# A change to a kernel

A Trainium2 kernel in Tile. Each change is traced through the code before it is run; then its result is given, and at the end why.

## The inputs

From the reference program:

~~~python
kernel_name = 'mk_hybrid_d2_jaxref_r8_b82ba6'
~~~

The reference program's inputs, by name, type and shape:

~~~text
L0_attn_a_x: float32 [4, 512, 256]
L0_attn_a_wq: float32 [256, 3072]
L0_attn_a_wkv_a: float32 [256, 128]
L0_attn_a_kv_norm_w: float32 [64]
L0_attn_a_wkv_b: float32 [64, 4096]
L0_attn_a_wo: float32 [2048, 256]
L0_attn_b_g_norm: float32 [256]
L0_attn_b_Wq: float32 [256, 2048]
L0_attn_b_Wkv: float32 [256, 256]
L0_attn_b_Wout: float32 [2048, 256]
L0_attn_b_g_out: float32 [256]
L0_ffn_weight: float32 [256, 256]
L0_ffn_scale: float32 [256]
L1_attn_a_Wq: float32 [256, 128]
L1_attn_a_Wk: float32 [256, 128]
L1_attn_a_Wv: float32 [256, 256]
L1_attn_a_Wg: float32 [256, 256]
L1_attn_a_Wgk1: float32 [256, 16]
L1_attn_a_Wgk2: float32 [16, 128]
L1_attn_a_bgk2: float32 [128]
L1_attn_a_norm_w: float32 [16]
L1_attn_a_Wo: float32 [256, 256]
L1_attn_b_lora_start_indices: int32 [4]
L1_attn_b_Wq: float32 [256, 256]
L1_attn_b_Aq: float32 [4, 16, 256]
L1_attn_b_Bq: float32 [4, 256, 16]
L1_attn_b_Wk: float32 [256, 256]
L1_attn_b_Ak: float32 [4, 16, 256]
L1_attn_b_Bk: float32 [4, 256, 16]
L1_attn_b_Wv: float32 [256, 256]
L1_attn_b_Av: float32 [4, 16, 256]
L1_attn_b_Bv: float32 [4, 256, 16]
L1_attn_b_Wo: float32 [256, 256]
L1_attn_b_Ao: float32 [4, 16, 256]
L1_attn_b_Bo: float32 [4, 256, 16]
L1_ffn_workspace: float32 [16, 256]
L1_ffn_compete_w: float32 [16, 256]
L1_ffn_compete_b: float32 [16]
L1_ffn_write_w: float32 [256, 256]
L1_ffn_write_b: float32 [256]
L1_ffn_in_proj_w: float32 [768, 256]
L1_ffn_in_proj_b: float32 [768]
L1_ffn_out_proj_w: float32 [256, 256]
L1_ffn_out_proj_b: float32 [256]
L1_ffn_ig_w: float32 [1, 256]
L1_ffn_ig_b: float32 [1]
L1_ffn_norm_pre_w: float32 [256]
L1_ffn_norm_post_w: float32 [256]
~~~

## The kernel

This version passes the check below. Parts that the changes do not touch are left out, as marked.

~~~python
from contextlib import ExitStack, contextmanager
import numpy as np
import concourse.bass as bass
import concourse.tile as tile
from concourse import mybir
from concourse.masks import make_causal_mask, make_identity
F32 = mybir.dt.float32
I32 = mybir.dt.int32
U32 = mybir.dt.uint32
AF = mybir.ActivationFunctionType
ALU = mybir.AluOpType
AX = mybir.AxisListType
P = 128
B = 4
T = 512
D = 256
NI = T // P
NC = D // P
H = 16
class Model:
    def __init__(self, ctx, tc, a):
        self.ctx, self.tc, self.nc, self.a = ctx, tc, tc.nc, a
        nc = self.nc
        self.cp = ctx.enter_context(tc.tile_pool(name="const", bufs=1))
        self.pp, self.banks = None, {}
        self.small = ctx.enter_context(tc.tile_pool(name="small", bufs=4))
        self.norm = ctx.enter_context(tc.tile_pool(name="norm", bufs=2))
# ... lines 28 to 33 left out
        self.ident = self.cp.tile([P, P], F32, name="ident", tag="ident")
        make_identity(nc, self.ident)
        self.ones = self.cp.tile([P, P], F32, name="ones", tag="ones")
# ... lines 37 to 46 left out
    def load(self, pool, name):
        ap = self.a[name]
        rows, cols = ap.shape
        if rows > P:
            t = pool.tile([P, rows // P, cols], F32, name=f"w_{name}", tag=f"w_{name}")
            self.nc.sync.dma_start(out=t, in_=ap.rearrange("(c p) n -> p c n", p=P))
        else:
            t = pool.tile([rows, cols], F32, name=f"w_{name}", tag=f"w_{name}")
            self.nc.sync.dma_start(out=t, in_=ap)
        return t
    def load_row(self, pool, name, parts):
        ap = self.a[name]
        n = ap.shape[1]
        t = pool.tile([parts, n], F32, name=f"r_{name}", tag=f"r_{name}")
        self.nc.sync.dma_start(out=t, in_=ap.partition_broadcast(parts))
        return t
    def load_col(self, pool, name):
        ap = self.a[name]
        n = ap.shape[1]
        p = min(n, P)
        t = pool.tile([p, n // p], F32, name=f"c_{name}", tag=f"c_{name}")
        self.nc.sync.dma_start(out=t, in_=ap.rearrange("o (c p) -> p (o c)", p=p))
        return t
    @contextmanager
    def psum(self, name, **banks):
        with self.tc.tile_pool(name=name, bufs=1, space=bass.MemoryType.PSUM) as self.pp:
            self.banks = banks
            yield
    def ps(self, tag):
        tag = tag if tag in self.banks else "mm"
        return self.pp.tile([P, 512], F32, name=f"ps_{tag}", tag=tag, bufs=self.banks[tag])
    def evac(self, out, in_, scale=None):
        self.n_evac += 1
        if self.n_evac % 2:
            if scale is None:
                self.nc.vector.tensor_copy(out, in_)
            else:
                self.nc.vector.tensor_scalar_mul(out, in_, scale)
        elif scale is None:
            self.nc.scalar.copy(out, in_)
        else:
            self.nc.scalar.mul(out, in_, scale)
    def rsqrt(self, out, in_, scale, eps):
        p = in_.shape[0]
        self.nc.scalar.activation(out, in_, AF.Sqrt, bias=self.eps[eps][:p], scale=scale)
        self.nc.vector.reciprocal(out, out)
    def layernorm(self, dst, src, logs=False):
        nc = self.nc
        st = self.small.tile([P, NI, 6], F32, name="ln_st", tag="ln_st")
        mv = self.small.tile([P, NI, 2], F32, name="ln_mv", tag="ln_mv")
        for i in range(NI):
            nc.vector.bn_stats(out=st[:, i, :], in_=src[:, i, :])
            nc.vector.bn_aggr(out=mv[:, i, :], in_=st[:, i, :])
        rstd = self.small.tile([P, NI], F32, name="ln_rstd", tag="ln_rstd")
        if logs:
            self.rpow(rstd, mv[:, :, 1], 1.0, 1e-5, self.tmps())
        else:
            self.rsqrt(rstd, mv[:, :, 1], 1.0, 1e-5)
        for i in range(NI):
            nc.vector.tensor_scalar(
                dst[:, i, :], src[:, i, :], mv[:, i, 0:1], rstd[:, i : i + 1],
                op0=ALU.subtract, op1=ALU.mult,
            )
    def feature_major(self, dst, src, gain=None):
        nc = self.nc
        for c in range(NC):
            pt = self.ps("tr")
            for i in range(NI):
                nc.tensor.transpose(pt[:, i * P : (i + 1) * P], src[:, i, c * P : (c + 1) * P], self.ident)
            if gain is None:
                self.evac(dst[:, c, :], pt)
            else:
                nc.vector.tensor_scalar_mul(dst[:, c, :], pt, gain[:, c : c + 1])
    def normed(self, b):
        xn = self.norm.tile([P, NI, D], F32, name="xn", tag="xn")
        xt = self.norm.tile([P, NC, T], F32, name="xt", tag="xt")
# ... lines 123 to 125 left out
    def mm(self, out, pairs):
        n = len(pairs)
        for k, (l, r) in enumerate(pairs):
            self.nc.tensor.matmul(out, lhsT=l, rhs=r, start=k == 0, stop=k == n - 1)
    def two(self):
        return self.pp.tile([P, 2, T], F32, name="ps_two", tag="two", bufs=self.banks["two"])
    SWAP = [(m + 16) % 32 for m in range(32)]
    def mla(self):
        nc, tc = self.nc, self.tc
        scale = (128 + 64) ** -0.5
        R = 64
        NG = H // 2
        with tc.tile_pool(name="mla_w", bufs=1) as wp, tc.tile_pool(name="mla_2", bufs=2) as p2, self.psum(
            "ps_mla", two=3, acc=2
        ):
# ... lines 141 to 183 left out
                    s.xt = self.norm.tile([P, NC, T], F32, name="xt", tag="xt")
# ... lines 185 to 193 left out
                    pk = self.ps("acc")
# ... lines 195 to 199 left out
                    s.kv = p2.tile([P, NI, 2, R], F32, name="kv", tag="kv")
# ... lines 201 to 210 left out
                    pa = self.ps("acc")
# ... lines 212 to 215 left out
                    pt = self.ps("acc")
# ... lines 217 to 276 left out
                po = self.ps("acc")
# ... lines 278 to 285 left out
                py = self.ps("acc")
# ... lines 287 to 290 left out
            with tc.manual_schedule(engines={mybir.EngineType.PE}):
# ... lines 292 to 299 left out
                for n in range(len(steps) + LAG + 4):
                    if n < len(steps):
                        b, g, i = steps[n]
                        prs[n] = scores(b, g, i)
                        if i == 0:
                            nb, ng = (b, g + 1) if g + 1 < NG else (b + 1, 0)
# ... lines 306 to 321 left out
    def ffn(self):
# ... lines 323 to 325 left out
        with tc.tile_pool(name="ffn", bufs=2) as p2:
            for b in range(B):
                xt = self.normed(b)
                y = p2.tile([P, NI, D], F32, name="fy", tag="fy")
                ss = self.small.tile([P, NI], F32, name="f_ss", tag="f_ss")
                for i in range(NI):
                    py = self.ps("mm")
                    self.mm(py[:, :D], [(xt[:, c, i * P : (i + 1) * P], w[:, c, :]) for c in range(NC)])
                    nc.vector.tensor_tensor(y[:, i, :], py[:, :D], s, op=ALU.mult)
                    sq = p2.tile([P, D], F32, name="fsq", tag="fsq")
# ... lines 336 to 365 left out
    def rpow(self, out, in_, mul, eps, tmp):
        nc = self.nc
        a, t = tmp
        nc.vector.tensor_scalar(a, in_, mul, eps, op0=ALU.mult, op1=ALU.add)
        nc.scalar.activation(out, a, AF.Ln)
        nc.scalar.activation(out, out, AF.Exp, scale=-0.5)
        nc.vector.tensor_tensor(t, a, out, op=ALU.mult)
        nc.vector.scalar_tensor_tensor(t, t, -0.5, out, op0=ALU.mult, op1=ALU.mult)
        nc.vector.scalar_tensor_tensor(out, t, 1.5, out, op0=ALU.add, op1=ALU.mult)
    def tmps(self):
        return [self.small.tile([P, NI], F32, name=f"rp{k}", tag=f"rp{k}") for k in range(2)]
    def cos(self, w):
        nc, tc = self.nc, self.tc
        wq, wkv, wo, spread = (w[n] for n in ("wq", "wkv", "wo", "spread"))
        NB = H // 4
        with tc.tile_pool(name="cos_2", bufs=2) as p2, self.psum("ps_cos", two=3, acc=2):
            def normed(b):
                xn = self.norm.tile([P, NI, D], F32, name="xn", tag="xn")
                xt = self.norm.tile([P, NC, T], F32, name="xt", tag="xt")
# ... lines 385 to 392 left out
            def keys(xt):
# ... lines 394 to 404 left out
                sq = p2.tile([P, NI, P], F32, name="cksq", tag="cksq", bufs=1)
# ... lines 406 to 413 left out
                pt = self.ps("acc")
# ... lines 415 to 422 left out
            bs = [Batch(n) for n in range(B * NB)]
            seq = {}
            def project(t, pair):
# ... lines 426 to 428 left out
                xt = seq[t.b]["xt"]
                pq = self.two()
# ... lines 431 to 433 left out
                sq = t.sq[pair] = p2.tile([P, 2, T], F32, name="csq", tag="csq")
# ... lines 435 to 437 left out
                pr = self.ps("acc")
# ... lines 439 to 441 left out
            def spread_rows(r, dst):
                for pair in range(2):
                    pb = self.two()
# ... lines 445 to 456 left out
            def scores(t, k, pair):
# ... lines 458 to 463 left out
                sc = self.two()
# ... lines 465 to 468 left out
            def values(t, k):
                po = self.ps("acc")
# ... lines 471 to 480 left out
            def output(ts):
                b = ts[0].b
                y = p2.tile([P, NI, D], F32, name="cy", tag="cy", bufs=1)
                for i in range(NI):
                    py = self.ps("acc")
# ... lines 486 to 534 left out
        nc.vector.tensor_scalar_mul(w["wq"], w["wq"], 8.0 ** -0.5)
        w["wz"] = wp.tile([P, NC, P], F32, name="gla_wz", tag="gla_wz")
        for c in range(NC):
            pz = self.ps("mm")
# ... lines 539 to 541 left out
    def gla(self, w):
        nc, tc = self.nc, self.tc
        wq, wk, wz, wv, wg, wo, bg, nw = (w[n] for n in ("wq", "wk", "wz", "wv", "wg", "wo", "bg", "nw"))
        rep = w["rep"].rearrange("p (k n) -> p k n", k=2)
        summ = w["sum"].rearrange("p (k n) -> p k n", k=2)
        DV, NB = 16, 4
        with tc.tile_pool(name="gla_2", bufs=2) as p2:
# ... lines 549 to 553 left out
            def prepare(b, part):
                s = seqs[b]
                if part == 0:
                    xn = self.norm.tile([P, NI, D], F32, name="xn", tag="xn")
                    s.xt = self.norm.tile([P, NC, T], F32, name="xt", tag="xt")
# ... lines 559 to 567 left out
                    pz = self.ps("mm")
# ... lines 569 to 578 left out
                elif part == 2:
                    pv = self.two()
# ... lines 581 to 584 left out
                elif part == 3:
                    pq = self.two()
# ... lines 587 to 590 left out
            def gate(b):
                s = seqs[b]
                pg = self.two()
# ... lines 594 to 598 left out
            def states(b, n):
# ... lines 600 to 610 left out
                for pv in pvs:
                    kv = p2.tile([P, 2, T], F32, name="gkv", tag="gkv")
                    nc.vector.tensor_tensor(kv, pv, k, op=ALU.mult)
                    st = p2.tile([P, 2, T], F32, name="gs", tag="gs", bufs=3)
# ... lines 615 to 618 left out
                    sq = p2.tile([P, 2, T], F32, name="gqs", tag="gqs", bufs=4)
# ... lines 620 to 622 left out
            def reads(b, n, qs):
# ... lines 624 to 627 left out
                    s.po.append(self.ps("acc"))
                for r in range(4):
                    nc.tensor.matmul(
                        s.po[c][r * 32 : (r + 1) * 32, :], lhsT=summ[:, odd, :], rhs=qs[r // 2][:, r % 2, :],
                        start=odd == 0, stop=odd == 1,
                    )
                if odd:
                    if c == 0:
                        s.sq = p2.tile([P, NC, T], F32, name="gsq", tag="gsq")
                        s.o = p2.tile([P, NC, T], F32, name="go", tag="go")
                    nc.scalar.activation(s.sq[:, c, :], s.po[c], AF.Square)
                    nc.scalar.activation(s.o[:, c, :], s.po[c], AF.Copy)
            def output(b, part):
                s = seqs[b]
                if part == 0:
                    pr = self.ps("mm")
                    self.mm(pr, [(w["heads"], s.sq[:, c, :]) for c in range(NC)])
                    s.rs = p2.tile([P, T], F32, name="grs", tag="grs", bufs=1)
                    a, t = [p2.tile([P, T], F32, name=f"grp{k}", tag=f"grp{k}", bufs=1) for k in range(2)]
                    nc.vector.tensor_scalar(a, pr, 1.0 / DV, 1e-5, op0=ALU.mult, op1=ALU.add)
                    nc.scalar.activation(s.rs, a, AF.Ln)
                    nc.scalar.activation(s.rs, s.rs, AF.Exp, scale=-0.5)
                    nc.gpsimd.tensor_tensor(t, a, s.rs, op=ALU.mult)
                    nc.gpsimd.tensor_tensor(t, t, s.rs, op=ALU.mult)
                    nc.gpsimd.tensor_scalar(t, t, -0.5, 1.5, op0=ALU.mult, op1=ALU.add)
                    nc.gpsimd.tensor_tensor(s.rs, s.rs, t, op=ALU.mult)
                    for c in range(NC):
                        nc.vector.scalar_tensor_tensor(
                            s.o[:, c, :], s.o[:, c, :], nw[:, c : c + 1], s.rs, op0=ALU.mult, op1=ALU.mult
                        )
                    nc.gpsimd.tensor_tensor(s.o, s.o, s.g, op=ALU.mult)
                else:
                    self.project_add(b, s.o, wo, tag="mm")
            nc.scalar.preload_act_table_set("natural_log_exp_and_others")
            with tc.manual_schedule(engines={mybir.EngineType.PE}):
# ... lines 663 to 673 left out
                                prepare(b + 1, part)
                    if b and m == 1:
                        output(b - 1, 0)
                    if b and m == 2:
                        output(b - 1, 1)
                    if held:
                        reads(*held)
                    held = (b, m, qs) if b < B else None
    def project_add(self, b, ot, wo, tag="acc"):
        for i in range(NI):
            py = self.ps(tag)
            cols = slice(i * P, (i + 1) * P)
            self.mm(py[:, :D], [(ot[:, c, cols], wo[:, c, :]) for c in range(NC)])
# ... lines 687 to 897 stand in the diff
        st = wp.tile([P, 4], I32, name="lo_st", tag="lo_st")
        nc.sync.dma_start(out=st, in_=self.a["lo_starts"].partition_broadcast(P))
        w = {n: self.load(wp, f"lo_{n}") for n in ("aqk", "bqk", "wqk", "avo", "bvo", "wvo", "lidx")}
        w["cos"], w["sin"] = self.load(wp, "rope16_c"), self.load(wp, "rope16_s")
        stf = wp.tile([P, 4], F32, name="lo_stf", tag="lo_stf")
        nc.vector.tensor_copy(stf, st)
        cnt = wp.tile([P, B], F32, name="lo_cnt", tag="lo_cnt")
        for b in range(B):
            le = wp.tile([P, 4], F32, name=f"lo_le{b}", tag=f"lo_le{b}")
            nc.vector.tensor_scalar(le, stf, float(b), None, op0=ALU.is_le)
            nc.vector.tensor_reduce(cnt[:, b : b + 1], le, axis=AX.X, op=ALU.add)
        nc.vector.tensor_scalar(cnt, cnt, 1.0, 0.0, op0=ALU.subtract, op1=ALU.max)
        w["lm"] = lm = wp.tile([P, B], F32, name="lo_lm", tag="lo_lm")
        nc.vector.tensor_scalar(lm, cnt, 3.0, w["lidx"], op0=ALU.min, op1=ALU.is_equal)
        return w
    def lora(self, w):
# ... lines 914 to 916 left out
        with tc.tile_pool(name="lora_1", bufs=1) as p1, tc.tile_pool(name="lora_2", bufs=2) as p2, self.psum(
            "ps_lora", two=2, mm=3, acc=1
        ):
            wide, vv, nmt = [], [], []
            for s in range(2):
                t = p1.tile([P, 2, H, 32], F32, name=f"lo_wide{s}", tag=f"lo_wide{s}")
                nc.gpsimd.memset(t, 0.0)
                nc.gpsimd.memset(t[:, 1, :, ONE : ONE + 1], 1.0)
                wide.append(t)
                t = p1.tile([P, NI, H, 32], F32, name=f"lo_v{s}", tag=f"lo_v{s}")
                nc.gpsimd.memset(t, 0.0)
                nc.gpsimd.memset(t[:, :, :, ONE : ONE + 1], 1.0)
                vv.append(t)
                t = p1.tile([P, NI, P], F32, name=f"lo_nm{s}", tag=f"lo_nm{s}")
                nc.gpsimd.memset(t, 0.0)
                nmt.append(t)
            def adapted(b, n, base):
                am = p2.tile([P, D], F32, name=f"lo_am{n}", tag=f"lo_am{n}")
                nc.vector.tensor_scalar_mul(am, w[f"a{n}"], lm[:, b : b + 1])
                wb = p2.tile([P, NC, 512], F32, name=f"lo_w{n}b", tag=f"lo_w{n}b")
                for c in range(NC):
                    pw = self.ps("mm")
                    self.mm(pw, [(am[:, c * P : (c + 1) * P], w[f"b{n}"])])
                    nc.vector.tensor_tensor(wb[:, c, :], w[f"w{n}"][:, c, :], pw, op=ALU.add)
                return wb
            for b in range(B):
                wqk, wvo = adapted(b, "qk", None), adapted(b, "vo", None)
                xt = self.normed(b)
                v = vv[b % 2]
                qkt = [p2.tile([P, G, T], F32, name=f"lo_t{n}", tag=f"lo_t{n}") for n in range(2)]
                for i in range(NI):
                    cols = slice(i * P, (i + 1) * P)
                    pv = self.ps("mm")
                    self.mm(pv[:, :D], [(xt[:, c, cols], wvo[:, c, :D]) for c in range(NC)])
                    self.evac(v[:, i, :, :DK], pv[:, :D].rearrange("p (h d) -> p h d", d=DK))
                    pq = self.ps("mm")
# ... lines 953 to 964 left out
                        pt = self.ps("mm")
# ... lines 966 to 973 left out
                qt, kt = qkt
                on = p2.tile([P, NI, H, DK], F32, name="lo_on", tag="lo_on", bufs=1)
                def maxima(g):
                    nm = nmt[g % 2]
                    for i in range(NI):
                        n = (i + 1) * P
                        for pair in range(2):
                            sc = self.two()
# ... lines 982 to 988 left out
                            at = nm[:, i, pair * 64 : pair * 64 + 64].rearrange("p (k d) -> p k d", d=32)
# ... lines 990 to 992 left out
                    pt = self.ps("mm")
# ... lines 994 to 998 left out
                def weights(g, qm):
                    exs = []
                    for j in range(NI):
# ... lines 1002 to 1004 left out
                        for pair in range(2):
                            sc = self.two()
# ... lines 1007 to 1009 left out
                            hs = slice(pair * 2, pair * 2 + 2)
                            nc.scalar.activation(ex[:, hs, :], sc[:, :, :n], AF.Exp)
# ... lines 1012 to 1016 left out
                def values(g, ex):
                    po = self.ps("acc")
                    for j in range(NI):
                        for k in range(4):
                            nc.tensor.matmul(
                                po[k * 32 : (k + 1) * 32, j * P :], lhsT=v[:, j, g * 4 + k, :],
# ... lines 1023 to 1025 left out
                    self.evac(og, po)
                    pt = self.ps("mm")
                    for i in range(NI):
                        nc.tensor.transpose(pt[:, i * P : (i + 1) * P], og[:, i * P : (i + 1) * P], self.ident)
                    pt = pt.rearrange("p (i h d) -> p i h d", i=NI, h=4)
                    rd = self.small.tile([P, NI, 4], F32, name="lo_rd", tag="lo_rd")
                    nc.vector.reciprocal(rd, pt[:, :, :, ONE])
                    nc.vector.tensor_tensor(
                        on[:, :, g * 4 : (g + 1) * 4, :], pt[:, :, :, :DK],
                        rd.unsqueeze(3).to_broadcast([P, NI, 4, DK]), op=ALU.mult,
# ... lines 1036 to 1042 left out
                ot = p2.tile([P, NC, T], F32, name="lo_ot", tag="lo_ot", bufs=1)
                self.feature_major(ot, on.rearrange("p i h d -> p i (h d)"))
# ... lines 1045 to 1050 left out
def emit(tc, aps):
    with ExitStack() as ctx:
        m = Model(ctx, tc, aps)
        four = dict(mm=2, tr=2, sc=2, acc=2)
        m.mla()
        with tc.tile_pool(name="cos_w", bufs=1) as wp:
            cos = m.cos_load(wp)
            with m.psum("ps_first", **four):
                m.ffn()
            m.cos(cos)
        with tc.tile_pool(name="late_w", bufs=1) as wp:
            ws, lora = m.ws_load(wp), m.lora_load(wp)
            with m.psum("ps_mid", two=2, acc=2, mm=2):
                with tc.tile_pool(name="gla_w", bufs=1) as gp:
# ... lines 1065 to 1074 stand in the diff
    f = {k: np.asarray(v) for k, v in inp.items()}
    def row(name):
        return f[name].reshape(1, -1)
    d = {"x": f["L0_attn_a_x"].reshape(B * T, D)}
    g = {k[len("L0_attn_a_") :]: v for k, v in f.items() if k.startswith("L0_attn_a_")}
    wq = g["wq"].reshape(D, H, 192)
    d["mla_wqn"] = wq[:, :, :128].transpose(2, 1, 0).reshape(128, H * D)
    def turned(m):
        return m.reshape(D, -1, 2, 16, 2).transpose(0, 1, 2, 4, 3).reshape(D, -1)
    d["mla_wqa"] = turned(wq[:, :, 128:])
    d["mla_wkv"] = g["wkv_a"][:, :64]
    d["mla_kpa"] = np.tile(turned(g["wkv_a"][:, 64:]), 2)
    d["mla_nw"] = np.tile(row("L0_attn_a_kv_norm_w"), 2)
    wkvb = g["wkv_b"].reshape(64, H, 256)
    d["mla_wkb"] = wkvb[:, :, :128].transpose(2, 1, 0).reshape(128, H * 64)
    d["mla_wvb"] = wkvb[:, :, 128:].transpose(2, 1, 0).reshape(128, H * 64)
    d["mla_wo"] = g["wo"]
    f32 = np.float32
    pos = np.arange(T, dtype=f32)
    inv = f32(1.0) / f32(10000.0) ** (np.arange(0, 64, 2, dtype=f32) / f32(64))
    ang = (pos[:, None] * inv.astype(f32)).T
    c, s = np.cos(ang).astype(f32), np.sin(ang).astype(f32)
    d["rope64_c"] = np.concatenate([c[:16], c[:16], c[16:], c[16:]] * 2)
    d["rope64_s"] = np.concatenate([s[:16], -s[:16], s[16:], -s[16:]] * 2)
    inv = f32(10000.0) ** (-np.arange(0, 16, 2, dtype=f32) / f32(16))
    ang = pos[:, None] * inv.astype(f32)
    d["rope16_c"] = np.cos(ang).astype(f32)
    d["rope16_s"] = np.sin(ang).astype(f32)
# ... lines 1103 to 1110 left out
    turn = np.arange(D).reshape(H, 16).T.reshape(-1)
# ... lines 1112 to 1115 left out
    d["gla_nw"] = np.repeat(g["norm_w"], H).reshape(1, -1)
    eye = np.eye(H, dtype=f32)
    two = np.eye(2, dtype=f32)
    d["gla_rep"] = np.tile(np.einsum("ij,hg->ihjg", two, eye).reshape(32, 2, H, 1), (4, 1, 1, 8)).reshape(P, -1)
    d["gla_sum"] = np.tile(np.einsum("ij,hg->hijg", two, eye)[:, None], (1, 8, 1, 1, 1)).reshape(P, -1)
    d["gla_heads"] = np.tile(eye, (8, 8))
    g = {k[len("L1_attn_b_") :]: v for k, v in f.items() if k.startswith("L1_attn_b_")}
    low = {n: g[f"A{n}"].reshape(64, D) for n in "qkvo"}
    up = {n: g[f"B{n}"].transpose(0, 2, 1).reshape(64, D) for n in "qkvo"}
    def halves(m):
        return m.reshape(-1, H, 8, 2).transpose(0, 3, 1, 2).reshape(-1, D)
    d["lo_starts"] = g["lora_start_indices"].reshape(1, 4)
    zero = np.zeros((64, D), f32)
    d["lo_wqk"] = np.concatenate([halves(g["Wq"].T), halves(g["Wk"].T)], axis=1)
    d["lo_aqk"] = np.concatenate([low["q"], low["k"]])
    d["lo_bqk"] = np.block([[halves(up["q"]), zero], [zero, halves(up["k"])]])
    d["lo_wvo"] = np.concatenate([g["Wv"].T, g["Wo"].T], axis=1)
    d["lo_avo"] = np.concatenate([low["v"], low["o"]])
# ... lines 1134 to 1152 stand in the diff
    nc = bacc.Bacc("TRN2", target_bir_lowering=False, num_devices=1)
    aps = {
        n: nc.dram_tensor(f"in_{n}", v.shape, mybir.dt.from_np(v.dtype), kind="ExternalInput").ap()
        for n, v in arrays.items()
    }
    aps["out"] = nc.dram_tensor("out_x", (B * T, D), F32, kind="ExternalOutput").ap()
    with tile.TileContext(nc) as tc:
        emit(tc, aps)
    return nc
def kernel(**inputs):
    from concourse.bass_utils import run_bass_kernel_spmd
    arrays = layout(inputs)
    nc = build(arrays)
    r = run_bass_kernel_spmd(nc, [{f"in_{n}": v for n, v in arrays.items()}], core_ids=[0])
    return r.results[0]["out_x"].reshape(B, T, D)
~~~

## The check

Each version is built for the chip and then run in the instruction-level simulator with its race detector on. The run must end, and the outputs must be finite and agree with the reference within bounds. A version can fail by a data race, a semaphore race, a deadlock, NaN or inf, wrong values, a read of memory that it has not written, or a refusal by the build. The simulator fills memory that was never written with NaN and refuses most reads of bytes that still belong to an earlier tile. Tile gives a tile its slot at its first write; tiles of one tag take their slots in the order in which the code first writes them, while other ready work may be reordered; a deadlock over slots is found when the kernel is built.

## Change 1, to the kernel above

~~~diff
--- before.py
+++ after.py
@@ -687,211 +687,235 @@
             self.nc.vector.tensor_tensor(self.x[b][:, i, :], self.x[b][:, i, :], py[:, :D], op=ALU.add)
     def ws_load(self, pool):
         nc = self.nc
-        w = {n: self.load(pool, f"ws_{n}") for n in ("cw", "ww", "wq", "wk", "wv", "wo", "hm")}
-        w |= {n: self.load_row(pool, f"ws_{n}", 64) for n in ("wb", "bv")}
-        w |= {n: self.load_row(pool, f"ws_{n}", P) for n in ("ob", "post")}
-        w |= {n: self.load_col(pool, f"ws_{n}") for n in ("pre", "cb", "bq", "bk")}
+        w = {n: self.load(pool, f"ws_{n}") for n in ("cw", "ww", "wq", "wk", "wv", "wo")}
+        w |= {n: self.load_row(pool, f"ws_{n}", P) for n in ("wb", "ob", "post")}
+        w |= {n: self.load_col(pool, f"ws_{n}") for n in ("pre", "cb", "bq", "bkv")}
         w["slots"] = self.load(pool, "ws_slots")
         for c in range(NC):
             nc.vector.tensor_scalar_mul(w["cw"][:, c, :], w["cw"][:, c, :], w["pre"][:, c : c + 1])
-        w["iota"] = pool.tile([64, T], F32, name="ws_iota", tag="ws_iota")
+        nc.vector.tensor_tensor(w["slots"], w["slots"], w["wb"], op=ALU.add)
+        nc.vector.tensor_scalar_mul(w["ob"], w["ob"], 0.25)
+        w["iota"] = pool.tile([P, T], F32, name="ws_iota", tag="ws_iota")
         nc.gpsimd.iota(
             w["iota"], pattern=[[1, T]], base=0, channel_multiplier=0, allow_small_or_imprecise_dtypes=True
         )
-        w["kk"] = pool.tile([P, NC, B, 32], F32, name="ws_kk", tag="ws_kk")
-        nc.vector.memset(w["kk"], 0.0)
+        w["at"] = []
+        for k in range(2):
+            t = pool.tile([P, NI, 4, 32], F32, name=f"ws_at{k}", tag=f"ws_at{k}")
+            nc.gpsimd.memset(t, 0.0)
+            w["at"].append(t)
         return w
+    def ws_group(self, w, bs, p1, p2):
+        nc = self.nc
+        nb, R, S = len(bs), 32 * len(bs), 16
+        g0 = bs[0]
+        one = w["slots"][:R]
+        tile = lambda shape, name: p1.tile(shape, F32, name=f"ws_{name}{g0}", tag=f"ws_{name}{g0}")
+        xf = [tile([P, NI, D], f"xf{k}") for k in range(nb)]
+        xt = [tile([P, NC, T], f"xt{k}") for k in range(nb)]
+        rms = tile([P, nb, NI], "rms")
+        for k, b in enumerate(bs):
+            self.layernorm(xf[k], self.x[b], True)
+        slots = w["slots"]
+        yield
+        for rnd in range(2):
+            sq = []
+            for k in range(nb):
+                pt = self.two()
+                for c in range(NC):
+                    for i in range(NI):
+                        nc.tensor.transpose(
+                            pt[:, c, i * P : (i + 1) * P], xf[k][:, i, c * P : (c + 1) * P], self.ident
+                        )
+                nc.vector.tensor_copy(xt[k], pt)
+                s = p2.tile([P, NC, T], F32, name="ws_sq", tag="ws_sq")
+                nc.scalar.activation(s, pt, AF.Square)
+                sq.append(s)
+            yield
+            pl, pn = self.ps("acc"), self.ps("acc")
+            for po, lhs, rhs in ((pn, None, sq), (pl, w["cw"], xt)):
+                for c in range(NC):
+                    for k in range(nb):
+                        nc.tensor.matmul(
+                            po[k * 32 : (k + 1) * 32, :], lhsT=self.ones[:, :32] if lhs is None else lhs[:, c, :],
+                            rhs=rhs[k][:, c, :], start=c == 0, stop=c == NC - 1,
+                        )
+            ls, a, t = (tile([R, T], n) for n in ("ls", "ra", "rt"))
+            self.rpow(ls, pn[:R, :], 1.0 / D, 1e-6, (a, t))
+            nc.vector.tensor_tensor(ls, ls, pl[:R, :], op=ALU.mult)
+            nc.vector.tensor_scalar_add(ls, ls, w["cb"][:R])
+            top = tile([R, 8], "top")
+            nc.vector.max(out=top, in_=ls)
+            idx = p1.tile([R, 8], U32, name=f"ws_idx{g0}", tag=f"ws_idx{g0}")
+            nc.vector.max_index(out=idx, in_max=top, in_values=ls)
+            idf, wt, nm, sm = tile([R, 8], "idf"), tile([R, 4], "wt"), tile([R, 1], "nm"), tile([R, 1], "sm")
+            nc.vector.tensor_scalar_mul(nm, top[:, 0:1], -1.0)
+            nc.scalar.activation(wt, top[:, 0:4], AF.Exp, bias=nm, accum_out=sm)
+            nc.vector.tensor_copy(idf, idx)
+            nc.vector.reciprocal(sm, sm)
+            nc.vector.tensor_scalar_mul(wt, wt, sm)
+            sel = [p2.tile([R, T], F32, name=f"ws_sel{k}", tag=f"ws_sel{k}", bufs=1) for k in range(4)]
+            for k in range(4):
+                nc.vector.tensor_scalar(
+                    sel[k], w["iota"][:R], idf[:, k : k + 1], wt[:, k : k + 1], op0=ALU.is_equal, op1=ALU.mult
+                )
+                if k == 1:
+                    nc.gpsimd.tensor_tensor(sel[0], sel[0], sel[1], op=ALU.add)
+            nc.vector.tensor_tensor(sel[2], sel[2], sel[3], op=ALU.add)
+            nc.vector.tensor_tensor(sel[0], sel[0], sel[2], op=ALU.add)
+            yield
+            pt = self.ps("acc")
+            for i in range(NI):
+                nc.tensor.transpose(
+                    pt[:, i * R : (i + 1) * R], sel[0][:, i * P : (i + 1) * P], self.ident[:R, :R]
+                )
+            selt = tile([P, NI, R], "selt")
+            nc.scalar.copy(selt, pt[:, : NI * R].rearrange("p (i s) -> p i s", s=R))
+            yield
+            pg = self.ps("acc")
+            for i in range(NI):
+                for k in range(nb):
+                    nc.tensor.matmul(
+                        pg[k * 32 : (k + 1) * 32, :D], lhsT=selt[:, i, k * 32 : (k + 1) * 32], rhs=xf[k][:, i, :],
+                        start=i == 0, stop=i == NI - 1,
+                    )
+            got = tile([R, D], "got")
+            nc.vector.tensor_copy(got, pg[:R, :D])
+            def turned(src, name):
+                pt = self.ps("acc")
+                for c in range(NC):
+                    nc.tensor.transpose(pt[:, c * R : (c + 1) * R], src[:, c * P : (c + 1) * P], self.ident[:R, :R])
+                dst = tile([P, NC, R], name)
+                nc.scalar.copy(dst, pt[:, : NC * R].rearrange("p (c s) -> p c s", s=R))
+                return dst
+            yield
+            gt = turned(got, "gt")
+            yield
+            pw = self.ps("acc")
+            self.mm(pw[:R, :D], [(gt[:, c, :], w["ww"][:, c, :]) for c in range(NC)])
+            new = tile([R, D], f"new{rnd}")
+            nc.vector.tensor_tensor(new, pw[:R, :D], slots[:R], op=ALU.add)
+            r1 = tile([R, 1], "r1")
+            junk = tile([R, D], "junk")
+            nc.scalar.activation(junk, new, AF.Square, accum_out=r1)
+            self.rpow(r1, r1, 1.0 / D, 1e-6, (tile([R, 1], "r1a"), tile([R, 1], "r1t")))
+            nc.vector.scalar_tensor_tensor(new, new, r1, w["post"][:R], op0=ALU.mult, op1=ALU.mult)
+            yield
+            st = turned(new, "st")
+            if rnd == 0:
+                slots = tile([R, D], "slotb")
+                nc.gpsimd.tensor_tensor(slots, new, w["wb"][:R], op=ALU.add)
+            yield
+            pk = self.ps("acc")
+            for n, wn in enumerate(("wk", "wv")):
+                for e in range(NC):
+                    at = (n * NC + e) * R
+                    self.mm(
+                        pk[:, at : at + R], [(w[wn][:, c, e * P : (e + 1) * P], st[:, c, :]) for c in range(NC)]
+                    )
+            kv = tile([P, 2 * NC, R], "kv")
+            nc.vector.tensor_tensor(
+                kv, pk[:, : 4 * R].rearrange("p (n s) -> p n s", s=R),
+                w["bkv"].unsqueeze(2).to_broadcast([P, 2 * NC, R]), op=ALU.add,
+            )
+            yield
+            pf, pb = self.two(), self.two()
+            for h in range(4):
+                m, e = h % 2, h // 2
+                r = slice(m * 64, m * 64 + 64)
+                for c in range(NC):
+                    at = (e * NC + c) * R
+                    nc.tensor.matmul(
+                        pf[:, m, at : at + R], lhsT=w["wq"][r, e, c * P : (c + 1) * P], rhs=kv[r, e, :],
+                        start=True, stop=True,
+                    )
+                nc.tensor.matmul(
+                    pb[:1, m, e * R : (e + 1) * R], lhsT=w["bq"][r, e : e + 1], rhs=kv[r, e, :],
+                    start=True, stop=True,
+                )
+            wqk = tile([P, 2, 2, NC, nb, 32], "wqk")
+            nc.scalar.copy(wqk.rearrange("p m e c b s -> p m (e c b s)"), pf[:, :, : 2 * NC * R])
+            cst = tile([1, 2, 2, nb, 32], "cst")
+            nc.vector.tensor_copy(cst.rearrange("p m e b s -> p m (e b s)"), pb[:1, :, : 2 * R])
+            yield
+            pv = self.two()
+            for k in range(nb):
+                for h in range(4):
+                    m, e = h % 2, h // 2
+                    r, at = slice(m * 64, m * 64 + 64), (m * 2 + e) * 32
+                    nc.tensor.matmul(
+                        pv[at : at + 32, k // 2, k % 2 * D : (k % 2 + 1) * D],
+                        lhsT=kv[r, NC + e, k * 32 : (k + 1) * 32], rhs=w["wo"][r, e, :], start=True, stop=True,
+                    )
+            vo = tile([P, nb, D], "vo")
+            nc.vector.tensor_tensor(
+                vo, pv.rearrange("p a (k d) -> p (a k) d", d=D)[:, :nb, :],
+                w["ob"].unsqueeze(1).to_broadcast([P, nb, D]), op=ALU.add,
+            )
+            yield
+            ats = []
+            for k in range(nb):
+                ps = self.ps("acc")
+                for i in range(NI):
+                    cols = slice(i * P, (i + 1) * P)
+                    self.mm(
+                        ps[:, cols].rearrange("p (m e s) -> p m e s", m=2, e=2),
+                        [(xt[k][:, c, cols], wqk[:, :, :, c, k, :]) for c in range(NC)]
+                        + [(self.ones[:1, :], cst[:, :, :, k, :])],
+                    )
+                s3 = ps.rearrange("p (g s) -> p g s", s=32)[:, :, :S]
+                mx = p2.tile([P, NI * 4], F32, name="ws_mx", tag="ws_mx")
+                nc.vector.tensor_reduce(mx, s3, axis=AX.X, op=ALU.max)
+                full = w["at"][k % 2].rearrange("p i h s -> p (i h) s")
+                at = full[:, :, :S]
+                nc.vector.tensor_tensor(at, s3, mx.unsqueeze(2).to_broadcast([P, NI * 4, S]), op=ALU.subtract)
+                nc.scalar.activation(at, at, AF.Exp, scale=1.0 / 8)
+                nc.vector.tensor_reduce(mx, at, axis=AX.X, op=ALU.add)
+                nc.vector.reciprocal(mx, mx)
+                nc.gpsimd.tensor_tensor(at, at, mx.unsqueeze(2).to_broadcast([P, NI * 4, S]), op=ALU.mult)
+                ats.append(w["at"][k % 2])
+                yield
+            atts = []
+            for k in range(nb):
+                pt = self.ps("acc")
+                for i in range(NI):
+                    nc.tensor.transpose(
+                        pt[:, i * P : (i + 1) * P], ats[k][:, i, :, :].rearrange("p h s -> p (h s)"), self.ident
+                    )
+                att = p2.tile([P, T], F32, name="ws_att", tag="ws_att")
+                nc.scalar.copy(att, pt)
+                atts.append(att)
+                yield
+            for k in range(nb):
+                py = self.two().rearrange("p a (i d) -> p (a i) d", d=D)
+                for i in range(NI):
+                    self.mm(py[:, i, :], [(atts[k][:, i * P : (i + 1) * P], vo[:, k, :])])
+                nc.vector.tensor_tensor(xf[k], xf[k], py, op=ALU.add)
+                for i in range(NI):
+                    junk2 = p2.tile([P, D], F32, name="ws_junk2", tag="ws_junk2")
+                    nc.scalar.activation(junk2, xf[k][:, i, :], AF.Square, accum_out=rms[:, k, i : i + 1])
+                self.rpow(rms[:, k, :], rms[:, k, :], 1.0 / D, 1e-6, self.tmps())
+                for i in range(NI):
+                    nc.vector.scalar_tensor_tensor(
+                        xf[k][:, i, :], xf[k][:, i, :], rms[:, k, i : i + 1], w["post"], op0=ALU.mult, op1=ALU.mult
+                    )
+                if rnd == 1:
+                    nc.gpsimd.tensor_tensor(self.x[bs[k]], self.x[bs[k]], xf[k], op=ALU.add)
+                yield
     def ws(self, w):
         nc, tc = self.nc, self.tc
-        S = 16
         with tc.tile_pool(name="ws_1", bufs=1) as p1, tc.tile_pool(name="ws_2", bufs=2) as p2:
-            xf = [p1.tile([P, NI, D], F32, name=f"xf{b}", tag=f"xf{b}") for b in range(B)]
-            xt = [p1.tile([P, NC, T], F32, name=f"xft{b}", tag=f"xft{b}") for b in range(B)]
-            rs = p1.tile([P, B, NI], F32, name="ws_rs", tag="ws_rs")
-            def rms_stats():
-                for b in range(B):
-                    for i in range(NI):
-                        sq = p2.tile([P, D], F32, name="ws_sq", tag="ws_sq")
-                        nc.scalar.activation(sq, xf[b][:, i, :], AF.Square, accum_out=rs[:, b, i : i + 1])
-                self.rsqrt(rs, rs, 1.0 / D, 1e-6)
-            for b in range(B):
-                self.layernorm(xf[b], self.x[b])
-            slots = w["slots"]
-            for rnd in range(2):
-                rms_stats()
-                pl = self.ps("acc")
-                lg = p1.tile([P, NI, B, S], F32, name="ws_lg", tag="ws_lg")
-                for b in range(B):
-                    self.feature_major(xt[b], xf[b])
-                    for i in range(NI):
-                        at = (i * B + b) * S
-                        self.mm(
-                            pl[:, at : at + S],
-                            [(xt[b][:, c, i * P : (i + 1) * P], w["cw"][:, c, :]) for c in range(NC)],
-                        )
-                nc.vector.tensor_tensor(
-                    lg,
-                    pl[:, : NI * B * S].rearrange("p (i b s) -> p i b s", i=NI, b=B),
-                    rs.rearrange("p b i -> p i b").unsqueeze(3).to_broadcast([P, NI, B, S]),
-                    op=ALU.mult,
-                )
-                pt = self.ps("tr")
-                for i in range(NI):
-                    nc.tensor.matmul(
-                        pt[:64, i * P : (i + 1) * P], lhsT=lg[:, i, :, :].rearrange("p b s -> p (b s)"),
-                        rhs=self.ident, start=True, stop=True,
-                    )
-                ls = p1.tile([64, T], F32, name="ws_ls", tag="ws_ls")
-                nc.vector.tensor_scalar_add(ls, pt[:64, :], w["cb"])
-                top = p1.tile([64, 8], F32, name="ws_top", tag="ws_top")
-                nc.vector.max(out=top, in_=ls)
-                idx = p1.tile([64, 8], U32, name="ws_idx", tag="ws_idx")
-                nc.vector.max_index(out=idx, in_max=top, in_values=ls)
-                idf = p1.tile([64, 8], F32, name="ws_idf", tag="ws_idf")
-                nc.vector.tensor_copy(idf, idx)
-                nm = p1.tile([64, 1], F32, name="ws_nm", tag="ws_nm")
-                nc.vector.tensor_scalar_mul(nm, top[:, 0:1], -1.0)
-                wt = p1.tile([64, 4], F32, name="ws_wt", tag="ws_wt")
-                sm = p1.tile([64, 1], F32, name="ws_sm", tag="ws_sm")
-                nc.scalar.activation(wt, top[:, 0:4], AF.Exp, bias=nm, accum_out=sm)
-                nc.vector.reciprocal(sm, sm)
-                nc.vector.tensor_scalar_mul(wt, wt, sm)
-                sel = p1.tile([64, T], F32, name="ws_sel", tag="ws_sel")
-                for k in range(4):
-                    one = sel if k == 0 else p2.tile([64, T], F32, name="ws_one", tag="ws_one")
-                    nc.vector.tensor_scalar(
-                        one, w["iota"], idf[:, k : k + 1], wt[:, k : k + 1],
-                        op0=ALU.is_equal, op1=ALU.mult,
-                    )
-                    if k:
-                        nc.gpsimd.tensor_tensor(sel, sel, one, op=ALU.add)
-                pt = self.ps("tr")
-                for i in range(NI):
-                    nc.tensor.transpose(
-                        pt[:, i * 64 : (i + 1) * 64], sel[:, i * P : (i + 1) * P], self.ident[:64, :64]
-                    )
-                selt = p1.tile([P, NI, 64], F32, name="ws_selt", tag="ws_selt")
-                nc.vector.tensor_copy(selt, pt[:, : NI * 64].rearrange("p (i s) -> p i s", s=64))
-                pg = self.ps("mm")
-                for c in range(NC):
-                    for b in range(B):
-                        at = c * 64 + b * S
-                        self.mm(
-                            pg[:, at : at + S],
-                            [
-                                (xf[b][:, i, c * P : (c + 1) * P], selt[:, i, b * S : (b + 1) * S])
-                                for i in range(NI)
-                            ],
-                        )
-                got = p1.tile([P, NC, 64], F32, name="ws_got", tag="ws_got")
-                nc.vector.tensor_copy(got, pg[:, :P].rearrange("p (c s) -> p c s", s=64))
-                pw = self.ps("mm")
-                self.mm(pw[:64, :D], [(got[:, c, :], w["ww"][:, c, :]) for c in range(NC)])
-                new = p2.tile([64, D], F32, name="ws_new", tag="ws_new")
-                nc.vector.tensor_tensor(new, pw[:64, :D], w["wb"], op=ALU.add)
-                nc.vector.tensor_tensor(new, new, slots, op=ALU.add)
-                sq = p2.tile([P, D], F32, name="ws_sq", tag="ws_sq")
-                r1 = p1.tile([64, 1], F32, name="ws_r1", tag="ws_r1")
-                nc.scalar.activation(sq[:64], new, AF.Square, accum_out=r1)
-                self.rsqrt(r1, r1, 1.0 / D, 1e-6)
-                nc.vector.scalar_tensor_tensor(new, new, r1, w["post"][:64], op0=ALU.mult, op1=ALU.mult)
-                slots = new
-                pt = self.ps("tr")
-                for c in range(NC):
-                    nc.tensor.transpose(
-                        pt[:, c * 64 : (c + 1) * 64], slots[:, c * P : (c + 1) * P], self.ident[:64, :64]
-                    )
-                st = p1.tile([P, NC, 64], F32, name="ws_st", tag="ws_st")
-                nc.vector.tensor_copy(st, pt[:, :P].rearrange("p (c s) -> p c s", s=64))
-                sr = p1.tile([P, NC, B, 4, S], F32, name="ws_sr", tag="ws_sr")
-                for c in range(NC):
-                    nc.gpsimd.tensor_copy(
-                        sr[:, c, :, :, :],
-                        st[:, c, :].rearrange("p (b s) -> p b s", b=B).unsqueeze(2).to_broadcast([P, B, 4, S]),
-                    )
-                pk = self.ps("mm")
-                for ec in range(NC):
-                    self.mm(
-                        pk[:, ec * 64 : (ec + 1) * 64],
-                        [(w["wk"][:, c, ec * P : (ec + 1) * P], st[:, c, :]) for c in range(NC)],
-                    )
-                for ec in range(NC):
-                    for half in range(2):
-                        r = slice(half * 64, half * 64 + 64)
-                        nc.vector.tensor_scalar_add(
-                            w["kk"][r, ec, :, half * S : (half + 1) * S],
-                            pk[r, ec * 64 : (ec + 1) * 64].rearrange("p (b s) -> p b s", b=B),
-                            w["bk"][r, ec : ec + 1],
-                        )
-                vv = p1.tile([64, B, D], F32, name="ws_vv", tag="ws_vv")
-                for b in range(B):
-                    pv = self.ps("mm")
-                    self.mm(
-                        pv[:64, :D],
-                        [(sr[:, c, b, :, :].rearrange("p h s -> p (h s)"), w["wv"][:, c, :]) for c in range(NC)],
-                    )
-                    nc.vector.tensor_tensor(vv[:, b, :], pv[:64, :D], w["bv"], op=ALU.add)
-                    nc.gpsimd.tensor_tensor(vv[:, b, :], vv[:, b, :], w["hm"], op=ALU.mult)
-                for b in range(B):
-                    qt = p2.tile([P, NC, T], F32, name="ws_qt", tag="ws_qt")
-                    for ec in range(NC):
-                        pq = self.ps("mm")
-                        self.mm(
-                            pq, [(w["wq"][:, c, ec * P : (ec + 1) * P], xt[b][:, c, :]) for c in range(NC)]
-                        )
-                        nc.scalar.activation(qt[:, ec, :], pq, AF.Identity, bias=w["bq"][:, ec : ec + 1])
-                    psc = self.ps("sc")
-                    for i in range(NI):
-                        for ec in range(NC):
-                            at = i * 64 + ec * 32
-                            self.mm(
-                                psc[:, at : at + 32],
-                                [(qt[:, ec, i * P : (i + 1) * P], w["kk"][:, ec, b, :])],
-                            )
-                    s3 = psc[:, : NI * 64].rearrange("p (g s) -> p g s", s=S)
-                    mx = p2.tile([P, NI * 4], F32, name="ws_mx", tag="ws_mx")
-                    nc.vector.tensor_reduce(mx, s3, axis=AX.X, op=ALU.max)
-                    at_ = p2.tile([P, NI * 4, S], F32, name="ws_at", tag="ws_at")
-                    nc.vector.tensor_tensor(
-                        at_, s3, mx.unsqueeze(2).to_broadcast([P, NI * 4, S]), op=ALU.subtract
-                    )
-                    nc.scalar.activation(at_, at_, AF.Exp, scale=1.0 / 8)
-                    nc.vector.tensor_reduce(mx, at_, axis=AX.X, op=ALU.add)
-                    nc.vector.reciprocal(mx, mx)
-                    nc.vector.tensor_tensor(
-                        at_, at_, mx.unsqueeze(2).to_broadcast([P, NI * 4, S]), op=ALU.mult
-                    )
-                    pt = self.ps("tr")
-                    for i in range(NI):
-                        nc.tensor.matmul(
-                            pt[:64, i * P : (i + 1) * P],
-                            lhsT=at_[:, i * 4 : (i + 1) * 4, :].rearrange("p h s -> p (h s)"),
-                            rhs=self.ident, start=True, stop=True,
-                        )
-                    att = p2.tile([64, T], F32, name="ws_att", tag="ws_att")
-                    nc.vector.tensor_copy(att, pt[:64, :])
-                    ct = p2.tile([P, NC, T], F32, name="ws_ct", tag="ws_ct")
-                    for ec in range(NC):
-                        pc = self.ps("sc")
-                        self.mm(pc, [(vv[:, b, ec * P : (ec + 1) * P], att)])
-                        self.evac(ct[:, ec, :], pc)
-                    for i in range(NI):
-                        py = self.ps("acc")
-                        self.mm(
-                            py[:, :D],
-                            [(ct[:, ec, i * P : (i + 1) * P], w["wo"][:, ec, :]) for ec in range(NC)],
-                        )
-                        nc.vector.tensor_tensor(xf[b][:, i, :], xf[b][:, i, :], py[:, :D], op=ALU.add)
-                        nc.gpsimd.tensor_tensor(xf[b][:, i, :], xf[b][:, i, :], w["ob"], op=ALU.add)
-                rms_stats()
-                for b in range(B):
-                    for i in range(NI):
-                        nc.vector.scalar_tensor_tensor(
-                            xf[b][:, i, :], xf[b][:, i, :], rs[:, b, i : i + 1], w["post"],
-                            op0=ALU.mult, op1=ALU.mult,
-                        )
-            for b in range(B):
-                nc.vector.tensor_tensor(self.x[b], self.x[b], xf[b], op=ALU.add)
+            nc.scalar.preload_act_table_set("natural_log_exp_and_others")
+            with tc.manual_schedule(engines={mybir.EngineType.PE}):
+                self.merge([self.ws_group(w, (0, 1), p1, p2), self.ws_group(w, (2, 3), p1, p2)], 8)
+    @staticmethod
+    def merge(gens, late):
+        n, left = 0, dict(enumerate(gens))
+        while left:
+            for k in list(left):
+                if n >= k * late and next(left[k], left) is left:
+                    del left[k]
+            n += 1
     ONE = 16
     def lora_load(self, wp):
         nc = self.nc
@@ -1065,10 +1089,10 @@
                     gla = m.gla_load(gp)
                     m.ffn()
                     m.gla(gla)
-            with m.psum("ps_ws", **four):
+            with m.psum("ps_ws", two=2, acc=4):
                 m.ws(ws)
             m.lora(lora)
-            with m.psum("ps_last", **four):
+            with m.psum("ps_last", two=2, acc=4):
                 m.ws(ws)
         m.store()
 def layout(inp):
@@ -1134,19 +1158,19 @@
     d["lo_bvo"] = np.block([[up["v"], zero], [zero, up["o"]]])
     d["lo_lidx"] = np.tile(np.repeat(np.arange(4, dtype=f32), 16), 2).reshape(P, 1)
     g = {k[len("L1_ffn_") :]: v for k, v in f.items() if k.startswith("L1_ffn_")}
-    d["ws_slots"] = np.tile(g["workspace"], (B, 1))
-    d["ws_cw"] = g["compete_w"].T
-    d["ws_cb"] = np.tile(g["compete_b"], B).reshape(1, 64)
+    w_in, b_in = g["in_proj_w"], g["in_proj_b"]
+    d["ws_slots"] = np.tile(np.pad(g["workspace"], ((0, 16), (0, 0))), (B, 1))
+    d["ws_cw"] = np.pad(g["compete_w"].T, ((0, 0), (0, 16)))
+    d["ws_cb"] = np.tile(np.pad(g["compete_b"], (0, 16)), B).reshape(1, P)
     d["ws_ww"] = g["write_w"].T
     d["ws_wb"] = row("L1_ffn_write_b")
-    for n, k in enumerate("qkv"):
-        d[f"ws_w{k}"] = g["in_proj_w"][n * D : (n + 1) * D].T
-        d[f"ws_b{k}"] = g["in_proj_b"][n * D : (n + 1) * D].reshape(1, D)
+    d["ws_wq"], d["ws_bq"] = w_in[:D], b_in[:D].reshape(1, D)
+    d["ws_wk"], d["ws_wv"] = w_in[D : 2 * D].T, w_in[2 * D :].T
+    d["ws_bkv"] = b_in[D:].reshape(1, 2 * D)
     d["ws_wo"] = g["out_proj_w"].T
     d["ws_ob"] = row("L1_ffn_out_proj_b")
     d["ws_pre"] = row("L1_ffn_norm_pre_w")
     d["ws_post"] = row("L1_ffn_norm_post_w")
-    d["ws_hm"] = np.kron(np.eye(4, dtype=f32), np.ones((16, 64), f32))
     return {k: np.ascontiguousarray(v) for k, v in d.items()}
 def build(arrays):
     import concourse.bacc as bacc
~~~

### Trace

1. Hunks in order.
- `ws_load`: drops `hm`, `bv`, `bk`, `kk`; widens `wb` and `iota` to 128 partitions; adds `bkv`. It folds `wb` into `slots`, scales `ob` by 0.25, and adds two zeroed `at` tiles.
- `ws_group`: a generator for two batches, with p1 tags suffixed by `g0`, shared p2 tags, and PSUM tags `two` and `acc`.
- `ws` and `merge`: PE under manual schedule, with the second generator eight steps late.
- `emit`: `ps_ws` and `ps_last` become `two=2, acc=4`.
- `layout`: slots padded 16 to 32, `wq` untransposed, `bkv` joined.

2. Banks and names. `two` is [P,2,512] fp32, two banks, so 2*2+4 = 8 banks. `ws_group` calls only `self.two()` and `self.ps("acc")`, and both tags exist. Of the dropped keys `kk`, `hm`, `bk`, `bv`, none is read in the new body. The local lambda `tile` hides the module name only inside the method.

3. Loads. `ws_slots` is (128,256), giving [128,256]. `ws_cw` is (256,32), giving [P,2,32]. `ws_cb` has 4*32=128 entries, giving [128,1]. `bkv` has 512 entries, giving [128,4], where columns 0,1 are K and 2,3 are V. `slots += wb` runs once in `ws_load`. `ws` runs twice, but `slots = w["slots"]` is a local name and round 0 rebinds it to `slotb`, so wb is not added twice. Group (2,3) reads `slots[:64]`, which equals rows 64..127 because the data is tiled.

4. Steps of a generator. Chunk 0 is layernorm, 1 `sq`, 2 logits and `sel`, 3 `selt`, 4 `got`, 5 `gt`, 6 `new`, 7 `st`, 8 `kv`, 9 `wqk`/`cst`, 10 `vo`, 11-12 scores, 13-14 `att`, 15-16 `py`; round 1 is 17..32. Group 0 runs chunk n at trip n, group 1 runs chunk n-8. The sentinel `next(left[k], left) is left` deletes group 0 at n=33 and group 1 at n=41; iteration is over a list copy.

5. Can the fixed PE order deadlock over slots? `ws_sq` (2 slots) is written at n=1 by group 0 and read at n=2; group 1 writes at 9 and reads at 10; then 17/18 and 25/26. `ws_sel{k}` (1 slot) lives over 2-3, 10-11, 18-19, 26-27. `ws_att` (2 slots) is written at 13,14 and read at 15,16; group 1 at 21,22 and 23,24; group 0 again at 29,30. Every old reader precedes the new writer in PE order. For PSUM, no tile crosses a `yield`: `pl, pn` take two of four `acc`, and `pf, pb` take both `two` slots and are copied out before the next `two`. Their evacuations depend only on earlier PE work. No cycle appears.

6. Shared `w["at"][k]`: group 0 writes at n=11,12 and transposes at 13,14; group 1 writes at 19,20. These are the same tile objects, so accesses are tracked. Only `[:, :, :16]` is rewritten, so columns 16..31 keep the memset zero, also in the second `ws` call.

7. p1 tags with one slot: `ls`, `ra`, `rt`, `wqk`, `vo` in round 1 follow the last round-0 readers. `new0`/`new1` are distinct, `slotb` is made once. Do suffixed tags collide? `xf0`+`0`, `xf1`+`0`, `xf0`+`2`, `xf1`+`2` all differ; `r1`, `r1a`, `r1t` differ. None collide.

8. Accumulation bits. In `pn`/`pl` the order is c=0,k=0; c=0,k=1; c=1,k=0; c=1,k=1 into partitions 0-31 and 32-63. Does the start of k=1 clear k=0's bits? The Trainium skill's PSUM page makes the zero region the bank times the quadrants written, and these are different quadrants. `pg` is the same over four i. In `ps`, each i group finishes its three matmuls before the next start in other columns, so clearing does no harm. Rows 0..63 of `pl`, `pn`, `pg` are all written, and readers take `[:R]`.

9. Row tiles. In `pf`, head m=0 contracts partitions 0-63 into bank 0 and m=1 contracts 64-127 into bank 1; `pb` likewise, so no bank gets both. In `pv` with nb=2, `k // 2` is 0 for both batches, so all eight matmuls share one bank. Could rows 0-63 and rows 64-127 collide there? Outputs start at `(m * 2 + e) * 32`: h=0 gives 0, h=1 gives 64, h=2 gives 32, h=3 gives 96. m=0 writes only quadrants 0,1 and m=1 only 2,3; k=1 repeats a quadrant from its own row tile. The skill's PSUM page measures the error for row tiles into one bank and quadrant, and calls each partition's bank a separate RAM; but it also quotes the vendor as forbidding row tiles in one bank. By the measured quadrant rule it is clean; a checker by whole bank could object. This stays a residual risk.

10. The constant row: `(self.ones[:1, :], cst[:, :, :, k, :])` has K=1 at partition 0, M=128, N=2*2*32=128, matching the output. Its row strip overlaps the K=128 matmuls around it, so it is not a disjoint row tile. The fill of `ones` lies in omitted lines.

11. Query folding. `wq[r, e, c*P:]` has output features e*128+m*64+d on partitions and inputs on columns; rhs `kv[r, e, :]` has the same features of K. The result is Wq^T k per input chunk c. `at = (e * NC + c) * R` gives 256 columns, matching `(e c b s)` = 2*2*2*32. `cst` takes 2R=128 = 2*2*32 columns and holds bq·k. Score = x·Wq^T k + bq·k, with the old scale 1/8. rhs x is the un-RMS-normed `xt`, as before.

12. Value folding. `kv[r, NC+e]` times `wo[r, e, :]` puts head (m,e) at rows (m*2+e)*32; the score columns use `(m e s)`, and transposing `p h s` gives the same row order. Weights per head sum to 1 over 16 slots, so four heads times 0.25 `ob` give `ob`. `pv` regions 0 and 1 of a=0 are written on all 128 partitions before the `[:, :nb, :]` read.

13. Do padded slots make NaN? Their logits are 0*rsqrt+0 = 0, so top is 0, exp is 1, `sm` is 4 and `wt` is 0.25. Whatever tied indices come back, `sel` is finite, `new` stays finite through eps, and `vo` rows are multiplied by exact zeros.

14. Numerics of selection. The old logit multiplied rs before transposing, the new one after: `ls * pl + cb`. `rpow` refines Ln/Exp with a Newton step. Top-4 choice could flip only on a near tie; `is_equal` compares exact small integers. `rpow(r1, r1, ...)` in place is sound, since `a` is formed before r1 is overwritten.

15. Operand legality. GpSimd touches only SBUF: `sel`, `slots`, `new`, `wb`, `at`, `mx`, `x`, `xf`, `iota`. Vector instructions take one PSUM input each. ScalarE and VectorE both read `pt` in chunk 1; Tile orders same-bank pairs of two engines within one tile. `transpose` of [64,128] uses `ident[:64,:64]`. K=64 operands start at 0 or 64 on both sides.

16. Space. Each group's p1 tiles take about 35 KiB, both 70; p2 about 22. The old ones came to about 70 in all, and late weights grow by about 1 KiB. Printed totals in the ws phase stay far below 208 KiB.

17. Weighing. Every slot, bit and index question closes. The riskiest new access is `pv[at : at + 32, k // 2, ...]` from two row tiles in one bank, closed by `at = (m * 2 + e) * 32`, which keeps their quadrants apart. The expectation is a pass, with smaller chances of a bank-level complaint or a flipped top-4 choice.

Verdict before the run: it passes the check (chance of passing: 82 in 100).

### Result

The version passed the check. It also gave the right result on a Trainium2 chip.

## Why change 1 passed

A near version failed with a data race:

~~~text
PsumBankConflict: PSUM bank conflict (core 0): PE WRITE(ps_two_8858) and the earlier PE WRITE(ps_two_8858) both use PSUM bank 0, partitions 0-31, and nothing orders them: the earlier instruction is PE instruction #3469 and engine PE is only synchronized with PE instructions through #3468. PSUM collision: two Tensor Engine matmuls from different row tiles (stationary operands at SBUF partitions 0 and 64, tiling mode 64x128) write the same PSUM bank quadrant (partitions 0-127 and 0-127) without ordering. The PE array runs different row tiles of one tiling mode concurrently; on trn2 this is NRT error 1004 (PSUM_COLLISION) at 4 or more fp32 columns per matmul and silently wrong sums at 1-2 colum [cut]
~~~

From that version to this one (the hunks that bear on the fault; one other is left out):

~~~diff
--- before.py
+++ after.py
@@ -820,29 +820,30 @@
             )
             yield
-            pf = self.two()
-            pb = self.ps("acc")
+            pf, pb = self.two(), self.two()
             for h in range(4):
-                r, e = slice(h % 2 * 64, h % 2 * 64 + 64), h // 2
+                m, e = h % 2, h // 2
+                r = slice(m * 64, m * 64 + 64)
                 for c in range(NC):
+                    at = (e * NC + c) * R
                     nc.tensor.matmul(
-                        pf[:, c, h * R : (h + 1) * R], lhsT=w["wq"][r, e, c * P : (c + 1) * P], rhs=kv[r, e, :],
+                        pf[:, m, at : at + R], lhsT=w["wq"][r, e, c * P : (c + 1) * P], rhs=kv[r, e, :],
                         start=True, stop=True,
                     )
                 nc.tensor.matmul(
-                    pb[:1, h * R : (h + 1) * R], lhsT=w["bq"][r, e : e + 1], rhs=kv[r, e, :], start=True, stop=True
+                    pb[:1, m, e * R : (e + 1) * R], lhsT=w["bq"][r, e : e + 1], rhs=kv[r, e, :],
+                    start=True, stop=True,
                 )
-            wqk = tile([P, NC, 4, nb, 32], "wqk")
-            nc.scalar.copy(
-                wqk.rearrange("p c h b s -> p c (h b s)"), pf[:, :, : 4 * R]
-            )
-            cst = tile([1, 4, nb, 32], "cst")
-            nc.vector.tensor_copy(cst.rearrange("p h b s -> p (h b s)"), pb[:1, : 4 * R])
+            wqk = tile([P, 2, 2, NC, nb, 32], "wqk")
+            nc.scalar.copy(wqk.rearrange("p m e c b s -> p m (e c b s)"), pf[:, :, : 2 * NC * R])
+            cst = tile([1, 2, 2, nb, 32], "cst")
+            nc.vector.tensor_copy(cst.rearrange("p m e b s -> p m (e b s)"), pb[:1, :, : 2 * R])
             yield
             pv = self.two()
             for k in range(nb):
                 for h in range(4):
-                    r, e = slice(h % 2 * 64, h % 2 * 64 + 64), h // 2
+                    m, e = h % 2, h // 2
+                    r, at = slice(m * 64, m * 64 + 64), (m * 2 + e) * 32
                     nc.tensor.matmul(
-                        pv[h * 32 : (h + 1) * 32, k // 2, k % 2 * D : (k % 2 + 1) * D],
+                        pv[at : at + 32, k // 2, k % 2 * D : (k % 2 + 1) * D],
                         lhsT=kv[r, NC + e, k * 32 : (k + 1) * 32], rhs=w["wo"][r, e, :], start=True, stop=True,
                     )
~~~

The place most easily broken is the per-head products, where `r = slice(m * 64, m * 64 + 64)` puts heads 0 and 2 on row tile 0 and heads 1 and 3 on row tile 64. The PSUM page says different row tiles may not write one bank at the same time, and measures the error within one bank and quadrant. The message says the PE runs row tiles of one mode concurrently.

`pf[:, m, at : at + R]` and `pb[:1, m, ...]` index the bank by `m`, so each bank has one row tile. `pv` does share a bank between row tiles. There `at = (m * 2 + e) * 32` keeps m=0 in quadrants 0 and 1 and m=1 in 2 and 3, and k=1 repeats each quadrant from the same row tile.

The near version wrote `pf[:, c, h * R : (h + 1) * R]`: heads 0 and 1 hit bank `c` from row tiles 0 and 64, on all 128 partitions. The message's `ps_two`, partitions 0 and 64, mode 64x128 and partitions 0-127 fit those lines and no other writer of a `two` tile in `ws_group`, since `pv` writes 32 partitions and the rest contract 128. Heads 0 and 1 are the first such pair of `pf`. Its `pb` shared a bank too. Its `pv` already used separate quadrants (`h * 32`). The chip run also gave the right result.

The trace in hindsight. Step 9 decided it, by asking which row tile writes which bank and quadrant. Three side remarks are false.

Step 11, "rhs x": in the score matmuls `xt[k][:, c, cols]` is the first of each pair, so `mm` passes it as `lhsT`, and `wqk` is the rhs. The old query projection had `xt` as rhs. The algebra of the step holds.

Step 14, "the new one after": the new code transposes no logits, since `pl` comes out with slots on partitions and `ls` multiplies it there.

Step 16, "about 70 in all": the old `ws` pools recount to about 45 KiB in `ws_1` and 30 in `ws_2`, so 75. The new 70 plus 22 holds.

The result settles step 9's doubt about a whole-bank objection for `pv`, and step 14's about a flipped top-4 choice on the tested inputs. Step 10's fill of `ones` rested on left-out lines.

To carry over. When a change splits matmuls over operands at SBUF partitions 0 and 64, list the PSUM bank and quadrant each row tile writes. Unordered writes from two row tiles of one tiling mode must not meet in one bank and quadrant, even at disjoint columns.
